# Reordering of the masked and adjacency matmuls within each attention accumulation group on TensorE

A Trainium2 kernel in raw Bass, reviewed for correctness before it was run.

## The reference

~~~python
import numpy as np
import jax
import jax.numpy as jnp
def _softmax(x, axis=-1):
    return jax.nn.softmax(x, axis=axis)
def _gelu(x):
    return jax.nn.gelu(x, approximate=True)
def _silu(x):
    return jax.nn.silu(x)
def _sigmoid(x):
    return jax.nn.sigmoid(x)
def _layernorm(x, axis=-1, eps=1e-05):
    m = jnp.mean(x, axis=axis, keepdims=True)
    v = jnp.var(x, axis=axis, keepdims=True)
    return (x - m) / jnp.sqrt(v + eps)
def _scatter_add(tgt, idx, src, axis=0):
    return tgt.at[idx].add(src)
def _segment_sum(src, seg, n):
    return jax.ops.segment_sum(src, seg, n)
kernel_name = 'mk_adj_ffn_d1_adj_r2_437445'
def setup_inputs(seed: int=0):
    np.random.seed(seed)
    _w = jnp.asarray
    def _rec_inputs():
        import jax
        import jax.numpy as jnp
        _gk = jax.random.key(seed)
        x = -0.0002928 + 1 * jax.random.normal(jax.random.fold_in(_gk, 1), (2048, 512), jnp.float32)
        _a = jax.random.bernoulli(jax.random.fold_in(_gk, 2), 0.0078125, (2048, 2048))
        _af = _a.astype(jnp.float32)
        adj = _af
        return (x, adj)
    x, adj = _rec_inputs()
    def _L0_gnn_setup():
        import jax, jax.numpy as jnp
        import numpy as np
        N = 2048
        D_IN = 512
        H = 16
        DH = D_IN // H
        ALPHA = 0.2
        MASK_VAL = -65500.0
        key = jax.random.key(seed)
        ks = jax.random.split(key, 7)
        x = jax.random.normal(ks[0], (N, D_IN), dtype=jnp.float32)
        adj = jax.random.randint(ks[1], (N, N), 0, 2).astype(jnp.float32)
        s = 1.0 / np.sqrt(D_IN)
        W_seq = jax.random.normal(ks[2], (D_IN, D_IN), dtype=jnp.float32) * s
        a1 = jax.random.normal(ks[3], (DH,), dtype=jnp.float32) / np.sqrt(DH)
        a2 = jax.random.normal(ks[4], (DH,), dtype=jnp.float32) / np.sqrt(DH)
        W_out = jax.random.normal(ks[5], (D_IN, D_IN), dtype=jnp.float32) * s
        b_out = jax.random.normal(ks[6], (D_IN,), dtype=jnp.float32) * 0.01
        return {'x': x, 'adj': adj, 'W_seq': W_seq, 'a1': a1, 'a2': a2, 'W_out': W_out, 'b_out': b_out}
    _L0_gnn_all = _L0_gnn_setup()
    _L0_gnn_in = {k: v for k, v in _L0_gnn_all.items() if k in ('W_seq', 'a1', 'a2', 'W_out', 'b_out')}
    del _L0_gnn_all
    def _L0_ffn_setup():
        import jax, jax.numpy as jnp
        import numpy as np
        DIM = 512
        LATENT = 256
        INTER = 256
        SHARED = 2048
        E = 8
        TOPK = 2
        NGROUP = 2
        TOPKG = 1
        NORM_TOPK = True
        SCALE = 1.0
        B, S = (2, 512)
        def relu2(x):
            r = jnp.maximum(x, 0.0)
            return r * r
        key = jax.random.key(seed)
        ks = jax.random.split(key, 8)
        def w(k, shape, std=0.02):
            return jax.random.normal(k, shape, dtype=jnp.float32) * std
        return {'x': jax.random.normal(ks[0], (B, S, DIM), dtype=jnp.float32), 'gate': w(ks[1], (E, DIM)), 'corr_bias': jnp.zeros((E,), jnp.float32), 'w1': w(ks[2], (E, INTER, LATENT)), 'w2': w(ks[3], (E, LATENT, INTER)), 'fc1_w': w(ks[4], (LATENT, DIM)), 'fc2_w': w(ks[5], (DIM, LATENT)), 'up_w': w(ks[6], (SHARED, DIM)), 'down_w': w(ks[7], (DIM, SHARED))}
    _L0_ffn_all = _L0_ffn_setup()
    _L0_ffn_in = {k: v for k, v in _L0_ffn_all.items() if k in ('gate', 'corr_bias', 'w1', 'w2', 'fc1_w', 'fc2_w', 'up_w', 'down_w')}
    del _L0_ffn_all
    return {'x': x, 'adj': adj, 'L0_gnn_W_seq': _L0_gnn_in['W_seq'], 'L0_gnn_a1': _L0_gnn_in['a1'], 'L0_gnn_a2': _L0_gnn_in['a2'], 'L0_gnn_W_out': _L0_gnn_in['W_out'], 'L0_gnn_b_out': _L0_gnn_in['b_out'], 'L0_ffn_gate': _L0_ffn_in['gate'], 'L0_ffn_corr_bias': _L0_ffn_in['corr_bias'], 'L0_ffn_w1': _L0_ffn_in['w1'], 'L0_ffn_w2': _L0_ffn_in['w2'], 'L0_ffn_fc1_w': _L0_ffn_in['fc1_w'], 'L0_ffn_fc2_w': _L0_ffn_in['fc2_w'], 'L0_ffn_up_w': _L0_ffn_in['up_w'], 'L0_ffn_down_w': _L0_ffn_in['down_w']}
def reference(x, adj, L0_gnn_W_seq, L0_gnn_a1, L0_gnn_a2, L0_gnn_W_out, L0_gnn_b_out, L0_ffn_gate, L0_ffn_corr_bias, L0_ffn_w1, L0_ffn_w2, L0_ffn_fc1_w, L0_ffn_fc2_w, L0_ffn_up_w, L0_ffn_down_w):
    import jax
    import jax.numpy as jnp
    def _L0_gnn_ref(x, adj, W_seq, a1, a2, W_out, b_out):
        import jax, jax.numpy as jnp
        import numpy as np
        N = 2048
        D_IN = 512
        H = 16
        DH = D_IN // H
        ALPHA = 0.2
        MASK_VAL = -65500.0
        seq = (x @ W_seq).reshape(N, H, DH)
        score1 = jnp.einsum('nhd,d->hn', seq, a1)
        score2 = jnp.einsum('nhd,d->hn', seq, a2)
        scores = score1[:, :, None] + score2[:, None, :]
        scores = jax.nn.leaky_relu(scores, negative_slope=ALPHA)
        scores = scores + (1.0 - adj)[None, :, :] * MASK_VAL
        attn = jax.nn.softmax(scores, axis=-1)
        hidden = jnp.einsum('hij,jhd->ihd', attn, seq).reshape(N, D_IN)
        hidden = hidden @ W_out + b_out
        return jax.nn.elu(hidden)
    def _L0_ffn_ref(x, gate, corr_bias, w1, w2, fc1_w, fc2_w, up_w, down_w):
        import jax, jax.numpy as jnp
        import numpy as np
        DIM = 512
        LATENT = 256
        INTER = 256
        SHARED = 2048
        E = 8
        TOPK = 2
        NGROUP = 2
        TOPKG = 1
        NORM_TOPK = True
        SCALE = 1.0
        B, S = (2, 512)
        def relu2(x):
            r = jnp.maximum(x, 0.0)
            return r * r
        Bv, Sv, D = x.shape
        xf = x.reshape(-1, D)
        N = xf.shape[0]
        scores = jax.nn.sigmoid(xf.astype(jnp.float32) @ gate.T)
        sfc = scores + corr_bias
        gs = E // NGROUP
        if NGROUP > 1:
            group_scores = jax.lax.top_k(sfc.reshape(N, NGROUP, gs), 2)[0].sum(-1)
            gidx = jax.lax.top_k(group_scores, TOPKG)[1]
            gmask = jnp.zeros((N, NGROUP), sfc.dtype).at[jnp.arange(N)[:, None], gidx].set(1.0)
            smask = jnp.repeat(gmask, gs, axis=1)
            sfc = jnp.where(smask > 0, sfc, 0.0)
        sel = jax.lax.top_k(sfc, TOPK)[1]
        top_scores = jnp.take_along_axis(scores, sel, axis=1)
        if NORM_TOPK:
            top_scores = top_scores / (top_scores.sum(-1, keepdims=True) + 1e-20)
        flat = sel.reshape(-1)
        perm = jnp.argsort(flat, stable=True)
        sorted_eid = flat[perm]
        scores_sorted = top_scores.reshape(-1)[perm]
        tok = perm // TOPK
        lat = xf @ fc1_w.T
        xs = lat[tok]
        out = jnp.zeros_like(xs)
        for e in range(E):
            he = relu2(xs @ w1[e].T) @ w2[e].T
            out = jnp.where((sorted_eid == e)[:, None], he, out)
        out = out * scores_sorted[:, None]
        comb = jnp.zeros((N, LATENT), out.dtype).at[tok].add(out)
        routed = comb @ fc2_w.T * SCALE
        shared = relu2(xf @ up_w.T) @ down_w.T
        return (routed + shared).reshape(Bv, Sv, D)
    x = x + _L0_gnn_ref(_layernorm(x, axis=-1), adj, L0_gnn_W_seq, L0_gnn_a1, L0_gnn_a2, L0_gnn_W_out, L0_gnn_b_out)
    x = x + _L0_ffn_ref(_layernorm(x, axis=-1)[None], L0_ffn_gate, L0_ffn_corr_bias, L0_ffn_w1, L0_ffn_w2, L0_ffn_fc1_w, L0_ffn_fc2_w, L0_ffn_up_w, L0_ffn_down_w)[0]
    return x
_drawn_inputs = setup_inputs
def setup_inputs(seed=0):
    import zlib
    import numpy as np
    out = dict(_drawn_inputs(seed))
    spreads = {'L0_ffn_corr_bias': (0.0, 0.8)}
    factors = {'L0_gnn_b_out': 6.335,
     'L0_ffn_gate': 8.0,
     'L0_ffn_w1': 8.0,
     'L0_ffn_w2': 8.0,
     'L0_ffn_fc1_w': 8.0,
     'L0_ffn_fc2_w': 8.0,
     'L0_ffn_up_w': 8.0,
     'L0_ffn_down_w': 8.0}
    for name, (base, spread) in spreads.items():
        noise = np.random.default_rng([zlib.crc32(name.encode()), seed]).standard_normal(out[name].shape)
        drawn = base * np.exp(spread * noise) if base else spread * noise
        out[name] = jnp.asarray(drawn.astype(out[name].dtype))
    for name, factor in factors.items():
        out[name] = (out[name] * factor).astype(out[name].dtype)
    return out
~~~

## The kernel before

This version passed the check below.

Parts that the change does not touch are left out, as marked.

~~~python
from contextlib import ExitStack
import concourse.bass as bass
from concourse import mybir
f32 = mybir.dt.float32
f16 = mybir.dt.float16
f8 = mybir.dt.float8e4
f32r = mybir.dt.float32r
u8 = mybir.dt.uint8
u32 = mybir.dt.uint32
i32 = mybir.dt.int32
ALU = mybir.AluOpType
ACT = mybir.ActivationFunctionType
AX = mybir.AxisListType
P = 128
N = 2048
D = 512
H = 16
DH = D // H
T = N // P
KD = D // P
W1 = DH + 1
WD = 2 * W1
WV = 2 * WD
IC = 1024
IT = IC // P
NIC = N // IC
MB = 4
AG = 4
UNITS = H * NIC
DVE_J = 6
E, LAT, INTER, SH = 8, 256, 256, 2048
TC = 512
NC_ = N // TC
TT = TC // P
KL, KI, FS = LAT // P, INTER // P, SH // P
STEPS = NC_ * FS
TILES = (2 * N + E * (P - 1)) // P
EARLY, LAGX = 12, 3
EPS = 1e-5
ALPHA = 0.2
STEEP = 2.0 ** 60
ONE8, MINUS8 = 56, 128
T_A = 12
VTOP = 2.0 ** 15
def build(nc, x, adjT, w_seqT, a_cols, a_mask, w_out, b_out, gateT, corr, w1T, w2T, fc1T, fc2T, upT, downT,
          ident_in, lower_in, tri_in, iota_in, out):
    s1_dram = nc.dram_tensor("s1_rows", (H, N), f32, kind="Internal").ap()
    x1_dram = nc.dram_tensor("x1_rows", (N, D), f32, kind="Internal").ap()
    xs_dram = nc.dram_tensor("sorted_latent_rows", (TILES * P, LAT), f32, kind="Internal").ap()
    y_dram = nc.dram_tensor("sorted_expert_rows", (TILES * P, LAT), f32, kind="Internal").ap()
    ctx = ExitStack()
    with ctx:
        def sem(name):
            return ctx.enter_context(nc.semaphore(name))
        bank = [ctx.enter_context(nc.psum_tensor(f"bank{i}", [P, 512], f32)) for i in range(8)]
        SB0 = -(-nc.sbuf_base // 32) * 32
        def place(name, off, shape, dt=f32):
            return nc.alloc_sbuf_tensor_at(name, [P] + shape, dt, offset=SB0 + 4 * off)[:]
        WORDS = (nc.sbuf_usable_end - SB0) // 4
        O_ARENA = T * H * W1
        hid_t = place("hid", 0, [O_ARENA])
        arena = place("arena", O_ARENA, [WORDS - O_ARENA])
        def at(off, words, dt=f32):
            v = arena[:, off - O_ARENA:off - O_ARENA + words]
            return v if dt == f32 else v.bitcast(dt)
        O_ADJ, O_V, O_M, O_VS, O_VT, O_S1B, O_SUM = O_ARENA, 16640, 24832, 41216, 43328, 44384, 46432
        O_SMALL = O_SUM + 4 * IT * WD
        adj8 = at(O_ADJ, 8192, f8).rearrange("p (j i) -> p j i", j=T)
        adjw = at(O_ADJ, 8192, u32).rearrange("p (j i) -> p j i", j=T)
        x_sb = at(O_M, 16384).rearrange("p (g s t d) -> p g s t d", g=2, s=2, t=T // 2)[:, :, 0, :, :]
        x_parts = place("x_parts", O_M, [2, 2, T // 2, KD, P], f32r)
        def raw_x(t):
            return x_sb[:, t // 8, t % 8, :]
        def xlo(t):
            return x_parts[:, t // 8, 0, t % 8, :, :]
        def xhi(t):
            return x_parts[:, t // 8, 1, t % 8, :, :]
        m8 = at(O_M, 16384, f8).rearrange("p (b j i) -> p b j i", b=MB, j=T)
        mu8 = at(O_M, 16384, u8).rearrange("p (b j i) -> p b j i", b=MB, j=T)
        mw = at(O_M, 16384, u32).rearrange("p (b j i) -> p b j i", b=MB, j=T)
        any_row = hid_t[:, 5 * IC:6 * IC]
        anyw = any_row.bitcast(u32).rearrange("p (j i) -> p j i", j=4)
        any8 = any_row.bitcast(f8).rearrange("p (j i) -> p j i", j=4)
        hid = hid_t.rearrange("p (t h c) -> p t h c", t=T, h=H)
        v_sb = at(O_V, T * D).rearrange("p (t d) -> p t d", t=T)
        vs = at(O_VS, 2112, f16).rearrange("p (b j c) -> p b j c", b=2, j=T)
        w_hi = place("w_high", N, [KD, D], f32r)
        w_lo = place("w_low", 3 * N, [KD, D], f32r)
        vtmp = at(O_VT, 1056).rearrange("p (j c) -> p j c", j=T)
        s1b = at(O_S1B, 2048).rearrange("p (b i) -> p b i", b=NIC)
        sums = at(O_SUM, 2 * IT * WD).rearrange("p (b t c) -> p b t c", b=2, t=IT)
        scaled = at(O_SUM + 2 * IT * WD, 2 * IT * WD).rearrange("p (b t c) -> p b t c", b=2, t=IT)
        sT = at(O_SUM, N)[0:4 * H, :]
        s1_rows = at(O_SUM, N)[0:H, :]
# ... lines 95 to 97 left out
        def small(words, dt=f32):
            top[0] += words
            assert top[0] <= WORDS
            return at(top[0] - words, words, dt)
        ident = small(P)
        ones16 = small(P // 2, f16)
# ... lines 104 to 131 left out
        O_SMALL_END = top[0]
# ... lines 133 to 149 left out
        X_BANK = [bank[0], bank[1], bank[5]]
        SEQ_BANK = [bank[2], bank[3]]
        WA_BANK = bank[7]
        ST_BANK = [bank[4], bank[7]]
        ROW_BANK = [bank[4], bank[5], bank[0], bank[1]]
        DEG_BANK = [bank[6], bank[7]]
        TOP_BANK = bank[6]
        X_GROUPS = ((0, 2), (2, 4), (4, 8), (8, 12), (12, 16))
        def x_group(t):
            return next(g for g, (a, b) in enumerate(X_GROUPS) if a <= t < b)
        def setup_loads(sp):
            for c in range(KD):
# ... lines 162 to 164 left out
            sp.wait_ge(st_copied, 6)
            sp.dma_start(s1_dram[0:2, 0:IC], s1_rows[0:2, 0:IC]).then_inc(s1_stored, 16)
            sp.wait_ge(s1_stored, 16)
            for k in range(2):
                sp.dma_start(s1b[:, k, :], s1_dram[k:k + 1, 0:IC].to_broadcast([P, IC])).then_inc(s1_staged[k], 16)
            sp.wait_ge(st_copied, 8)
            sp.dma_start(s1_dram[2:H, 0:IC], s1_rows[2:H, 0:IC]).then_inc(s1_stored, 16)
            sp.dma_start(s1_dram[:, IC:], s1_rows[:, IC:]).then_inc(s1_stored, 16)
            sp.wait_ge(s1_stored, 48)
        def setup_act(act):
# ... lines 175 to 238 left out
            nc.scalar.activation(nval, nval, ACT.Exp, scale=ALPHA).then_inc(exp_ready, 1)
            return copy_v
        def setup_pool(pool):
            nc.gpsimd.memset(inv_root, -0.5)
# ... lines 243 to 253 left out
            def load_adjacency(half):
                cols = slice(half * IC, (half + 1) * IC)
                for g in range(AG):
                    pool.dma_start(adj8[:, 4 * g:4 * g + 4, cols],
                                   adjT[512 * g:512 * g + 512, cols].rearrange("(j p) i -> p j i", p=P)
                                   ).then_inc(adj_loaded[half], 16)
# ... lines 260 to 270 left out
        def setup_dve(dve):
# ... lines 272 to 350 left out
            def any_neighbour(half):
                words = slice(half * IC // 4, (half + 1) * IC // 4)
                dve.wait_ge(adj_loaded[half], 16 * AG)
                if half:
# ... lines 355 to 391 left out
            any_neighbour(1)
            return apply_empty_rows
        def setup_pe(pe):
            terms = [(k, a, b) for k in range(KD) for a, b in ((0, 0), (0, 1), (1, 0))]
# ... lines 396 to 453 left out
            def spread_largest():
                pe.wait_ge(ones_ready, 1)
                pe.wait_ge(tops_ready, 3)
                nc.tensor.matmul(TOP_BANK[:, P:P + H], ones_h[0:H, :], topd[0:H, :], start=True, stop=True).then_inc(s_in_psum, 1)
            def degrees(half):
                pe.wait_ge(ones_ready, 1)
# ... lines 460 to 518 left out
        BROWS, BLOW = 64, 32
# ... lines 520 to 552 left out
        def normalise(pool, t):
            pool.wait_ge(rden_ready, 1 if t < IT else 2)
            if t == 2:
                pool.wait_ge(wo_low, 1)
# ... lines 557 to 572 left out
        def project_tile(pe, t):
            pe.wait_ge(ht_low, t + 1)
            if t >= 2:
                pe.wait_ge(pos_ready, t - 1)
            nc.tensor.matmul(bank[2 + t % 2][:, :], ones_r, bout_parts, start=True, stop=False)
            terms = [(k, a, b) for k in range(KD) for a, b in ((0, 0), (0, 1), (1, 0))]
            for n, (k, a, b) in enumerate(terms):
                last = nc.tensor.matmul(bank[2 + t % 2][:, :], hT[:, t % 2, a, k, :], wo_parts[:, b, k, :],
                                        start=False, stop=(n == len(terms) - 1))
            last.then_inc(y_in_psum, 1)
        PAIRS = H // 2
# ... lines 584 to 588 left out
        GROUPS = [(0, 3), (3, 3), (6, 2)]
        GROUP_OF = [(g, i - GROUPS[g][0]) for i in range(IT) for g in [min(i // 3, 2)]]
        with nc.Block() as block:
            @block.sync
            def _(sp):
                setup_loads(sp)
                def stage_s1(p, k):
                    sp.dma_start(s1b[:, k % 2, :],
                                 s1_dram[bass.ds(2 * p + k % 2, 1), (k // 2) * IC:(k // 2 + 1) * IC].to_broadcast([P, IC])
                                 ).then_inc(s1_staged[k % 2], 16)
                def body(p, last):
# ... lines 600 to 604 left out
                with sp.Fori(0, PAIRS - 1) as p:
                    body(p, False)
                body(PAIRS - 1, True)
                sp.wait_ge(ones_ready, 1)
                sp.dma_start(xs_dram.rearrange("(i p) c -> p i c", p=P),
# ... lines 610 to 618 left out
            def _(act):
# ... lines 620 to 629 left out
                def compare_rows(k, j0, j1):
                    for j in range(j0, j1):
                        last = nc.scalar.activation(m8[:, k, j, :], s1b[:, k % 2, :], ACT.Sigmoid,
                                                    bias=bias_now[:, k % 2, j:j + 1], scale=STEEP, saturate=False)
                    if j1 == T:
                        last.then_inc(act_compared, 1)
                def split_high(p, b):
                    act.wait_ge(prod_ready, 2 * p + b + 2)
                    nc.scalar.copy(vs[:, b, :, 0:WD], vtmp).then_inc(hi_copied, 1)
                def split_first(part, tiles):
                    act.wait_ge(prod_ready, part + 1)
                    nc.scalar.copy(vs[:, 0, tiles, 0:WD], vtmp[:, tiles, :]).then_inc(hi_copied, 1)
                def body(p, last):
                    for k in range(4):
# ... lines 644 to 677 left out
                with act.Fori(0, PAIRS - 1) as p:
                    body(p, False)
                act.wait_ge(wo_loaded, 16)
                act.wait_ge(c2_loaded, 48)
# ... lines 682 to 689 left out
            def _(dve):
# ... lines 691 to 697 left out
                def mask_own(p, k):
                    cols = slice((k // 2) * IC // 4, (k // 2 + 1) * IC // 4)
                    dve.wait_ge(dve_compared, 4 * p + k + 1)
                    nc.vector.tensor_tensor(mw[:, k, 0:DVE_J, :], mw[:, k, 0:DVE_J, :], adjw[:, 0:DVE_J, cols],
                                            ALU.bitwise_and).then_inc(own_masked, 1)
                def mask_acts(p, k):
                    cols = slice((k // 2) * IC // 4, (k // 2 + 1) * IC // 4)
                    dve.wait_ge(act_compared, 4 * p + k + 1)
                    dve.wait_ge(own_masked, 4 * p + k + 1)
# ... lines 707 to 715 left out
                def low_values(p, b):
                    dve.wait_ge(hi_copied, 2 * p + b + 2)
                    nc.vector.tensor_tensor(vs[:, b, :, WD:], vtmp, vs[:, b, :, 0:WD], ALU.subtract).then_inc(lo_ready, 1)
                def low_first(part, tiles):
                    dve.wait_ge(hi_copied, part + 1)
                    nc.vector.tensor_tensor(vs[:, 0, tiles, WD:], vtmp[:, tiles, :], vs[:, 0, tiles, 0:WD],
                                            ALU.subtract).then_inc(lo_ready, 1)
                def products_first(tiles):
                    n = tiles.stop - tiles.start
                    dve.wait_ge(v_copied, T)
                    for c, val in enumerate((bval, nval)):
                        nc.vector.tensor_tensor(vtmp[:, tiles, c * W1:c * W1 + DH], v_sb[:, tiles, 0:DH],
                                                val[:, tiles, 0:1].to_broadcast([P, n, DH]), ALU.mult)
                        last = nc.vector.tensor_copy(vtmp[:, tiles, c * W1 + DH:(c + 1) * W1], val[:, tiles, 0:1])
                    last.then_inc(prod_ready, 1)
                def split_low():
# ... lines 732 to 736 left out
                    nc.vector.tensor_copy(bout_parts[0:1, :], bout_high[0:1, :].bitcast(f32))
                    nc.vector.tensor_tensor(bout_parts[BLOW:BLOW + 1, :], bout_sb[BLOW:BLOW + 1, :],
                                            bout_high[BLOW:BLOW + 1, :].bitcast(f32), ALU.subtract)
                    nc.vector.tensor_scalar(ones_r, ident2, 0.0, 1.0, ALU.mult, ALU.add).then_inc(wo_low, 1)
                def body(p, last=False, first=False):
                    for k in range(4):
                        if last and k == 2:
                            dve.wait_ge(sums_free, UNITS)
                            nc.vector.reciprocal(rden[:, 0:IT, :], hid[:, 0:IT, :, DH]).then_inc(rden_ready, 1)
                            split_low()
                        if last and k == 3:
                            low_of_h(dve, 0)
                            low_of_h(dve, 1)
                        if k or not first:
                            dve.wait_ge(unit_in_psum, 4 * p + k + 1)
                            collect(p, k)
                        if not last:
                            if k >= 2:
                                low_values(p + 1, k % 2)
                            compare(p + 1, k)
                            mask_own(p + 1, k)
                        if k == 0:
                            mask_acts(p, 3)
                        elif not last:
                            mask_acts(p + 1, k - 1)
                dve.sem_inc(sums_ready, 2)
                dve.wait_ge(seq_in_psum, 8)
                compare(0, 0)
                mask_own(0, 0)
                compare(0, 1)
                mask_own(0, 1)
                mask_acts(0, 0)
                low_first(0, slice(0, T_A))
                products_first(slice(T_A, T))
                low_first(1, slice(T_A, T))
                compare(0, 2)
                mask_acts(0, 1)
                apply_empty_rows((2,))
                low_values(0, 1)
                apply_empty_rows((3,))
                mask_own(0, 2)
                dve.wait_ge(unit_in_psum, 1)
                collect(0, 0)
                mask_acts(0, 2)
                compare(0, 3)
                mask_own(0, 3)
                body(0, first=True)
                with dve.Fori(1, PAIRS - 1) as p:
                    body(p)
                body(PAIRS - 1, last=True)
            @block.gpsimd
            def _(pool):
                setup_pool(pool)
                def products(p, b, tiles=slice(0, T)):
                    h = 2 * p + b
                    vh = v_sb.rearrange("p t (h d) -> p t h d", h=H)[:, :, h, :]
                    n = tiles.stop - tiles.start
                    for c, val in enumerate((bval, nval)):
                        nc.gpsimd.tensor_tensor(vtmp[:, tiles, c * W1:c * W1 + DH], vh[:, tiles, :],
                                                val[:, tiles, bass.ds(h, 1)].to_broadcast([P, n, DH]), ALU.mult)
                        last = nc.gpsimd.tensor_copy(vtmp[:, tiles, c * W1 + DH:(c + 1) * W1], val[:, tiles, bass.ds(h, 1)])
                    last.then_inc(prod_ready, 1)
                def combine(p, k):
                    h = 2 * p + k % 2
                    tiles = slice((k // 2) * IT, (k // 2 + 1) * IT)
                    pool.wait_ge(sums_ready, 4 * p + k + 3)
                    for c in range(2):
                        last = nc.gpsimd.tensor_tensor(
                            scaled[:, k % 2, :, c * W1:(c + 1) * W1], sums[:, k % 2, :, c * W1:(c + 1) * W1],
                            coef[:, h, tiles, c:c + 1].to_broadcast([P, IT, W1]), ALU.mult)
                    last.then_inc(scaled_step, 1)
                    pool.wait_ge(scaled_step, 4 * p + k + 1)
                    nc.gpsimd.tensor_tensor(hid[:, tiles, h, :], scaled[:, k % 2, :, 0:W1],
                                            scaled[:, k % 2, :, W1:], ALU.add).then_inc(sums_free, 1)
                def body(p, first):
                    for k in range(4):
                        pool.wait_ge(dve_compared, 4 * p + k + 4)
                        if k or not first:
                            combine(p - (k == 0), (k - 1) % 4)
                        if k % 2 == 0:
                            pool.wait_ge(lo_ready, 2 * (p + 1) + k // 2 + 1)
                            products(p + 1, k // 2)
                pool.sem_inc(sums_free, 2)
                pool.wait_ge(bn_ready, 1)
                pool.wait_ge(v_copied, T_A)
                products(0, 0, slice(0, T_A))
                pool.wait_ge(v_copied, T)
                pool.wait_ge(lo_ready, 2)
                products(0, 1)
                body(0, True)
                with pool.Fori(1, PAIRS - 1) as p:
                    body(p, False)
                combine(PAIRS - 2, 3)
                combine(PAIRS - 1, 0)
                combine(PAIRS - 1, 1)
                normalise(pool, 0)
                normalise(pool, 1)
                combine(PAIRS - 1, 2)
                normalise(pool, 2)
                combine(PAIRS - 1, 3)
            @block.tensor
            def _(pe):
                setup_pe(pe)
                for p in range(PAIRS):
                    for k in range(4):
                        b = k % 2
                        if p == 0 and k == 0:
                            pe.wait_ge(lo_ready, 1)
                        elif k < 2:
                            pe.wait_ge(lo_ready, 2 * p + b + 2)
                        if p == PAIRS - 1 and k == 3:
                            pe.wait_ge(c2_loaded, 48)
                            transpose_h(pe, 0)
                            transpose_h(pe, 1)
                        pe.wait_ge(sums_ready, 4 * p + k + 1)
                        pe.wait_ge(m_ready, 4 * p + k + 1)
                        def products(i, tokens):
                            g, slot = GROUP_OF[i]
                            o = bank[3 * (k % 2) + g][:, slot * WV:(slot + 1) * WV]
                            od = o.rearrange("p (s c) -> p s c", s=2)[:, :, W1:WD]
                            for j in tokens:
                                last = nc.tensor.matmul(o, m8[:, k, j, i * P:(i + 1) * P], vs[:, b, j, :],
                                                        start=(j == 0), stop=(j == T - 1))
                                for ja in (tokens if j == tokens[0] else ()):
                                    nc.tensor.matmul(
                                        od, adj8[:, ja, (k // 2) * IC + i * P:(k // 2) * IC + (i + 1) * P],
                                        vs[:, b, ja, :].rearrange("p (s c) -> p s c", s=2)[:, :, W1:WD],
                                        start=False, stop=False, skip_group_check=True)
                            return last
                        ahead = [t0 for t0, n in GROUPS] if p == 0 and k == 0 else []
                        for i in ahead:
                            if i == ahead[-1]:
                                pe.wait_ge(v_copied, T - 1)
                            products(i, range(T_A))
                        if ahead:
                            pe.wait_ge(lo_ready, 2)
                        for i in ahead:
                            products(i, range(T_A, T))
                        for i in range(IT):
                            if i not in ahead:
                                last = products(i, range(T))
                        last.then_inc(unit_in_psum, 1)
                pe.wait_ge(wo_low, 1)
                pe.wait_ge(sums_ready, UNITS + 1)
                project_tile(pe, 0)
        def project_sync(sp):
            def store(t):
                sp.wait_ge(x1_ready, t + 1)
                sp.dma_start(x1_dram[t * P:(t + 1) * P, :], x1[:, t, :]).then_inc(
                    x1_stored if t < EARLY else x1_stored_late, 16)
            sp.wait_ge(zero_filled, 16)
            sp.dma_start(ident3, ident_in[:, :]).then_inc(late_consts, 16)
            sp.dma_start(tri, tri_in[:, :]).then_inc(late_consts, 16)
            sp.dma_start(corr_sb, corr[None, :].to_broadcast([P, E])).then_inc(late_consts, 16)
            sp.dma_start(lower_sb.rearrange("p e f -> p (e f)"), lower_in[None, :].to_broadcast([P, E * E])
                         ).then_inc(late_consts, 16)
            sp.dma_start(iota, iota_in[None, :].to_broadcast([P, TILES])).then_inc(late_consts, 16)
            for t in range(2, T):
                store(t - 2)
                sp.dma_start(xr[:, t % 2, :], x[t * P:(t + 1) * P, :]).then_inc(xr_loaded[t % 2], 16)
            sp.wait_ge(x1_stored, 16 * EARLY)
            sp.wait_ge(xn2_ready, EARLY)
            sp.dma_start(fc1_sb, fc1T.rearrange("(k p) l -> p k l", p=P)).then_inc(fc1_loaded, 16)
            for t in range(T - 2, T):
                store(t)
            sp.wait_ge(y_in_psum, T)
            sp.dma_start(acc_first, x1_dram[0:TC, :].rearrange("(t p) d -> p t d", p=P)).then_inc(x1_loaded[0], 16)
            sp.wait_ge(x1_stored_late, 16 * (T - EARLY))
        def project_act(act):
            half = FS // 2
            def elu_parts(t):
                act.wait_ge(y_in_psum, t + 1)
                if t >= 2:
                    act.wait_ge(x1_ready, t - 1)
                nc.scalar.activation(neg[:, t % 2, :], bank[2 + t % 2][:, :], ACT.Relu, scale=-1.0).then_inc(neg_step, 1)
                nc.scalar.activation(pos[:, t % 2, :], bank[2 + t % 2][:, :], ACT.Relu).then_inc(pos_ready, 1)
                act.wait_ge(neg_step, t + 1)
                nc.scalar.activation(neg[:, t % 2, :], neg[:, t % 2, :], ACT.Exp, scale=-1.0).then_inc(e_ready, 1)
            def norm(t):
                act.wait_ge(std2_ready, 3 * t + 3)
                if t >= 2:
                    act.wait_ge(xt2_in_psum, t - 1)
                nc.scalar.activation(xn2[:, t % 2, :], x1[:, t, :], ACT.Identity, bias=std2[:, t:t + 1],
                                     scale=rstd2[:, t:t + 1]).then_inc(xn2_ready, 1)
            def high_of_xt(t):
                act.wait_ge(xt2_in_psum, t + 1)
                nc.scalar.copy(xt[t // TT][:, 0, :, (t % TT) * P:(t % TT + 1) * P],
                               bank[4 + t % 2][:, :].rearrange("p (k n) -> p k n", k=KD)).then_inc(xth_copied, 1)
            for t in range(T):
                if 2 <= t + 1 < T:
                    copy_h(act, t + 1)
                elu_parts(t)
                if t == T - 2:
                    act.wait_ge(up_loaded, 16 * KD)
                    act.wait_ge(x1_stored, 16 * EARLY)
                    act.wait_ge(xn2_ready, EARLY)
                    high_a(act, 0)
                    high_a(act, 1)
                if t in (2, 4, 6, 8):
                    k = t // 2 - 1
                    act.dma_start(up_sb[:, k, :], upT[k * P:(k + 1) * P, :]).then_inc(up_loaded, 16)
                if t == 10:
                    act.dma_start(down_sb[:, 0:half, :], downT[0:half * P, :].rearrange("(f p) n -> p f n", p=P)
                                  ).then_inc(down_loaded[0], 16)
                if t >= LAGX:
                    high_of_xt(t - LAGX)
                if t >= 2:
                    norm(t - 2)
            act.dma_start(down_sb[:, half:, :], downT[half * P:, :].rearrange("(f p) n -> p f n", p=P)).then_inc(down_loaded[1], 16)
            norm(T - 2)
            relu(act, 0)
            high_of_xt(T - 3)
            norm(T - 1)
            high_a(act, 2)
            high_b(act, 0)
            relu(act, 1)
            high_h(act, 0)
            high_of_xt(T - 2)
            high_a(act, 3)
            high_b(act, 1)
            act.wait_ge(fc1_loaded, 16)
            act.wait_ge(x1_stored_late, 16 * (T - EARLY))
            act.wait_ge(xn2_ready, T)
            nc.scalar.copy(fcg[:, :, 0:LAT], fc1_sb)
            nc.scalar.copy(fcg[:, :, LAT:LAT + E], gate_sb).then_inc(fcg_high, 1)
            relu(act, 2)
            high_h(act, 1)
            high_of_xt(T - 1)
            high_a(act, 4)
            high_b(act, 2)
        def project_pool(pool):
            nc.gpsimd.memset(minus_one, -1.0)
            nc.gpsimd.memset(minus_half, -0.5).then_inc(ones_ready, 1)
            pool.wait_ge(ones_ready, 2)
            def root(t):
                pool.wait_ge(var2_ready, t + 1)
                nc.gpsimd.tensor_tensor(rstd2[:, t:t + 1], std2[:, t:t + 1], minus_half, ALU.pow).then_inc(std2_ready, 1)
                pool.wait_ge(std2_ready, 3 * t + 1)
                nc.gpsimd.tensor_tensor(std2[:, t:t + 1], mv2[:, t, 0:1], rstd2[:, t:t + 1], ALU.mult).then_inc(std2_ready, 1)
                pool.wait_ge(std2_ready, 3 * t + 2)
                nc.gpsimd.tensor_tensor(std2[:, t:t + 1], std2[:, t:t + 1], minus_one, ALU.mult).then_inc(std2_ready, 1)
            for t in range(T + 3):
                if t == 3:
                    normalise(pool, 3)
                if 3 <= t < T - 1:
                    normalise(pool, t + 1)
                if t >= 3:
                    root(t - 3)
# ... lines 985 to 1054 left out
        def spread(a, n):
            return a.rearrange("p (t o) -> p t o", o=1).to_broadcast([P, T, n])
        fc1_sb = place("fc1_sb", 0, [KD, LAT])
        sa = place("up_parts", 1024, [2, 2, KD, P], f32r)
        sb_ = place("down_parts", 3072, [2, 2, D], f32r)
        relu_sb = place("relu_sb", 5120, [2, TC])
        FCG = 2 * LAT + 2 * E
# ... lines 1062 to 1087 left out
        ORDER = (0, 1, 4, 5, 6, 7, 2, 3)
# ... lines 1089 to 1102 left out
        FINAL = (12, 13, 14, 15, 0, 1, 2, 3, 4, 5, 6, 7, 8, 9, 10, 11)
# ... lines 1104 to 1127 left out
        TERMS = ((0, 0), (0, 1), (1, 0))
# ... lines 1129 to 1176 left out
        def half_of(q):
            return ORDER[q // 2], q % 2
        with nc.Block() as block:
            @block.sync
# ... lines 1181 to 1252 left out
            def _(act):
# ... lines 1254 to 1301 left out
                def unit(s):
# ... lines 1303 to 1310 left out
                    if s == 3 * FS + 1:
                        return
                    high_b(act, s)
                    if 4 <= s < T + 4:
# ... lines 1315 to 1344 left out
            def _(dve):
# ... lines 1346 to 1350 left out
                def evict(c, tiles=range(TT)):
                    dve.wait_ge(x1_loaded[c % 2], 16 * (c // 2 + 1))
                    for t in tiles:
                        if t < TT - 1:
                            dve.wait_ge(ob_full, (TT - 1) * c + t + 1)
                        else:
                            dve.wait_ge(down_done, FS * (c + 1))
                        tt(accs[c][:, t, :], ob[t][:, :], accs[c][:, t, :], ALU.add).then_inc(acc_done, 1)
# ... lines 1359 to 1465 left out
                def finish_tile(f):
                    u = f - TT
                    if u < 0:
                        return
                    dve.wait_ge(fc2_in_psum, f + 1)
                    dve.wait_ge(base_loaded[u % 4], 16 * (u // 4 + 1))
                    tt(base[:, u % 4, :], bank[5][:, :], base[:, u % 4, :], ALU.add).then_inc(fin_done, 1)
                def unit(s):
# ... lines 1474 to 1486 left out
                    if s == 3 * FS + 1:
                        return
                    if s + 2 < STEPS:
                        low_a(dve, s + 2)
# ... lines 1491 to 1562 left out
            def _(pe):
                def latent(t):
                    pe.wait_ge(fcg_ready, 1)
                    if t < 2:
                        pe.wait_ge(xtl_ready, T - 1 + t)
                    else:
                        pe.wait_ge(lat_copied, t - 1)
                    b, cols = bank[4 + t % 2], slice((t % TT) * P, (t % TT + 1) * P)
                    for k in range(KD):
                        high, low = xt[t // TT][:, 0, k, cols], xt[t // TT][:, 1, k, cols]
                        if k < KD - 1:
                            nc.tensor.matmul(b[:, 0:LAT + 2 * E], high, fcg[:, k, 0:LAT + 2 * E], start=(k == 0), stop=False)
                        nc.tensor.matmul(b[:, 0:LAT], high, fcg[:, k, LAT + 2 * E:], start=False, stop=False,
                                         skip_group_check=True)
                        nc.tensor.matmul(b[:, 0:LAT + E], low, fcg[:, k, 0:LAT + E], start=False, stop=False,
                                         skip_group_check=True)
                    last = nc.tensor.matmul(b[:, 0:LAT + 2 * E], high, fcg[:, KD - 1, 0:LAT + 2 * E], start=False, stop=True)
                    last.then_inc(lat_in_psum, 1)
                def down(s):
# ... lines 1582 to 1584 left out
                    for t in range(TT):
# ... lines 1586 to 1589 left out
                        for a, b in TERMS:
                            last = nc.tensor.matmul(ob[t][:, :], hhl[:, s % 2, a, t * P:(t + 1) * P], sb_[:, s % 2, b, :],
                                                    start=(n == 0 and (a, b) == TERMS[0]),
                                                    stop=(n == FS - 1 and (a, b) == TERMS[-1]), skip_group_check=(c == 3))
                        if n == FS - 1 and t < TT - 1:
                            last.then_inc(ob_full, 1)
                    last.then_inc(down_done, 1)
                def ranks():
# ... lines 1598 to 1600 left out
                    m = chosen.rearrange("p t e -> p (t e)")
                    nc.tensor.matmul(bank[4][:, 0:P], tri, m, start=True, stop=True)
                    nc.tensor.matmul(bank[4][:, P:2 * P], ones_pp, m, start=True, stop=True).then_inc(rank_in_psum, 1)
                def transpose_xs(j):
                    pe.wait_ge(xs_loaded[j % 4], 16 * (j // 4 + 1))
# ... lines 1606 to 1610 left out
                def product(bank_, parts, weights, expert, w):
                    o = bank_[:, 0:LAT]
                    high, low = ([weights[:, bass.ds(expert, 1), w, k, h * LAT:(h + 1) * LAT] for k in range(2)] for h in range(2))
                    nc.tensor.matmul(o, parts[:, 0, 0, :], high[0], start=True, stop=False)
                    nc.tensor.matmul(o, parts[:, 0, 0, :], low[0], start=False, stop=False)
                    for k in range(2):
                        nc.tensor.matmul(o, parts[:, 1, k, :], high[k], start=False, stop=False)
                    nc.tensor.matmul(o, parts[:, 0, 1, :], high[1], start=False, stop=False)
                    return nc.tensor.matmul(o, parts[:, 0, 1, :], low[1], start=False, stop=True)
                def expert_up(j):
                    pe.wait_ge(xsT_ready, j + 1)
                    if j >= 2:
                        pe.wait_ge(eh_ready, j - 1)
                    else:
                        pe.wait_ge(acc_done, 2 * TT + j + 1)
                    product(UB[j % 2], xsT[:, j % 2], epair, expert_of[j], 0).then_inc(eup_in_psum, 1)
# ... lines 1627 to 1633 left out
                def expert_down(i):
                    pe.wait_ge(ehT_ready, i + 1)
                    if i >= 2:
                        pe.wait_ge(ey_ready, i - 1)
                    else:
                        pe.wait_ge(acc_done, 2 * TT + i + 3)
                    product(VB[i % 2], ehT[:, i % 2], epair, expert_of[i], 1).then_inc(ey_in_psum, 1)
# ... lines 1641 to 1649 left out
                def fc2(f):
# ... lines 1651 to 1654 left out
                    if u >= 1:
                        pe.wait_ge(fin_done, u)
                    o = ob[t - (T - TT)] if u < 0 else bank[5]
                    for n, (k, a, b) in enumerate([(k, a, b) for k in range(KL) for a, b in TERMS]):
                        last = nc.tensor.matmul(o[:, :], combT[:, j % 2, a, i, k, :], fc2_parts[:, b, k, :],
                                                start=(u >= 0 and n == 0), stop=(u >= 0 and n == KL * 3 - 1),
                                                skip_group_check=(u < 0))
                    last.then_inc(fc2_in_psum, 1)
                project_pe(pe)
# ... lines 1664 to 1699 left out
_INS = ["x", "adjT", "w_seqT", "a_cols", "a_mask", "w_out", "b_out", "gateT", "corr", "w1T", "w2T", "fc1T", "fc2T", "upT",
        "downT", "ident", "lower", "tri", "iota"]
def kernel(**inputs):
# ... lines 1703 to 1706 left out
    data = {
# ... lines 1708 to 1710 left out
        "a_cols": np.stack([np.tile(g["L0_gnn_a1"], P // DH), np.tile(g["L0_gnn_a2"], P // DH)], axis=1),
# ... lines 1712 to 1726 left out
    }
    nc = bacc.Bacc("TRN2", target_bir_lowering=False, num_devices=1)
    arrays, args = {}, []
    for name in _INS:
        a = np.ascontiguousarray(data[name])
        arrays[f"in_{name}"] = a
        args.append(nc.dram_tensor(f"in_{name}", a.shape, mybir.dt.from_np(a.dtype), kind="ExternalInput").ap())
    args.append(nc.dram_tensor("out_0", (N, D), f32, kind="ExternalOutput").ap())
    build(nc, *args)
    r = run_bass_kernel_spmd(nc, [arrays], core_ids=[0])
    return r.results[0]["out_0"]
~~~

## The change

In each attention unit, every tile `i` accumulates two kinds of matmul into one PSUM slot: the compare-mask product over all columns, and the adjacency product over the `nval` columns only. The change splits these into two helpers, `masked(j)` and `neighbours(j)`, and alternates them token tile by token tile instead of running every adjacency matmul straight after the first masked one. Tile 0 still opens the group with its masked matmul. Every later tile runs its adjacency product first, so that the masked product of the last tile closes the group and carries the semaphore.

~~~diff
--- before.py
+++ after.py
@@ -853,16 +853,23 @@
                         def products(i, tokens):
                             g, slot = GROUP_OF[i]
                             o = bank[3 * (k % 2) + g][:, slot * WV:(slot + 1) * WV]
                             od = o.rearrange("p (s c) -> p s c", s=2)[:, :, W1:WD]
+                            def masked(j):
+                                return nc.tensor.matmul(o, m8[:, k, j, i * P:(i + 1) * P], vs[:, b, j, :],
+                                                        start=(j == 0), stop=(j == T - 1))
+                            def neighbours(j):
+                                return nc.tensor.matmul(
+                                    od, adj8[:, j, (k // 2) * IC + i * P:(k // 2) * IC + (i + 1) * P],
+                                    vs[:, b, j, :].rearrange("p (s c) -> p s c", s=2)[:, :, W1:WD],
+                                    start=False, stop=False, skip_group_check=True)
                             for j in tokens:
-                                last = nc.tensor.matmul(o, m8[:, k, j, i * P:(i + 1) * P], vs[:, b, j, :],
-                                                        start=(j == 0), stop=(j == T - 1))
-                                for ja in (tokens if j == tokens[0] else ()):
-                                    nc.tensor.matmul(
-                                        od, adj8[:, ja, (k // 2) * IC + i * P:(k // 2) * IC + (i + 1) * P],
-                                        vs[:, b, ja, :].rearrange("p (s c) -> p s c", s=2)[:, :, W1:WD],
-                                        start=False, stop=False, skip_group_check=True)
+                                if j == 0:
+                                    masked(j)
+                                    neighbours(j)
+                                else:
+                                    neighbours(j)
+                                    last = masked(j)
                             return last
                         ahead = [t0 for t0, n in GROUPS] if p == 0 and k == 0 else []
                         for i in ahead:
                             if i == ahead[-1]:
~~~

## The check

The check is the build for the chip, then a run in the instruction-level simulator with its race detector on. The run must end, and the outputs must be finite and agree with the reference within bounds. The ways it can end:

A. it passes
B. a data race: two accesses to the same memory (SBUF, PSUM or DRAM) that nothing orders, a PSUM bank conflict among them
C. a semaphore race: a wait that different increments can meet, or an increment or clear that is not ordered with a wait and can change what the wait sees
D. deadlock or hang: instructions wait on each other for ever, whether the build finds the cycle, the simulator stops, or the run times out
E. NaN or inf turns up in an output or on the way
F. wrong values: finite, but they differ from the reference by more than the check allows
G. a read of memory that was never written or still holds another tile's data, or an access out of bounds
H. the build refuses the kernel: no space, an operand or instruction that the hardware rules do not allow, or a check of the builder such as low-precision accumulation
I. the chip stops the program with an error

## The review, before the run

The edit only permutes TensorE instructions inside `products(i, tokens)`. What matters is what the old order guaranteed: the group opener, the group closer, the carrier of the increment, the written-bits of the bank, and the waits in front.

**Opener and written-bits (highest risk).** `neighbours` always has `start=False`, so its columns must already be marked written or it overwrites. For `range(T)` and `range(T_A)` the first tile is `j == 0`. That branch runs `masked(0)` with `start=True` over all 132 columns of `o`, then `neighbours(0)` on the 66 columns of `od`. For `range(T_A, T)` the first instruction is now `neighbours(12)`, where it used to be `masked(12)`. The slot was opened by `masked(0)` of the earlier call, so the bits are set and it adds.

**Groups sharing a bank.** The Trainium skill's PSUM page says a starting matmul clears the bits of the whole 2 KiB bank on the quadrants it writes. A second start while a group is still open would therefore lose partial sums. `ahead` is `[0, 3, 6]`, one slot in each of banks 0, 1 and 2. Both halves of these three groups finish before tiles 1, 2, 4, 5 and 7 start. Later groups run one at a time over `range(T)`. A finished slot keeps its data when its bits are cleared, and nothing adds to it afterwards.

**Closer.** `stop=(j == T - 1)` is on `masked(15)`, which the else branch issues after `neighbours(15)`. No adjacency matmul follows the stop. `neighbours` keeps `skip_group_check=True`, so the group check sees the same masked sequence as before.

**Coverage.** Per slot there are still 16 masked and 16 adjacency matmuls, each `j` once: 0..11 and 12..15 in the split case, 0..15 otherwise. The operand slices match the old text with `ja` replaced by `j`.

**`last` and the semaphore.** `last` is assigned only in the else branch. Every token range used has a tile with `j > 0`, so it is always bound. `last.then_inc(unit_in_psum, 1)` takes the result for `i = 7`, which is `masked(15)` and the final matmul of the unit, as before. There is still one increment per unit, 32 in all, so DVE's waits of `4 * p + k + 1` are met unchanged. TensorE matmuls complete in program order, so this increment covers the adjacency reads too.

**Waits in front.** There is no wait inside `products`, before or after. The waits on `lo_ready`, `sums_ready`, `m_ready` and the `v_copied` wait for bank 2 (before `i == ahead[-1]`) stand at the same places. The first pass reads `vs` tiles 0..11 only. Tiles 12..15 are read after `pe.wait_ge(lo_ready, 2)`. Reads of `adj8`, `m8` and `vs` therefore lie between the same waits and the same increment, and no ordering edge is lost. `apply_empty_rows((2,))` and `((3,))` come before `mask_own(0, 2)` and `mask_acts(0, 2)` in DVE order. Unit (0,2) waits for its mask through `m_ready`, as before.

**Closures.** `masked` and `neighbours` capture `o`, `od`, `i`, `k`, `b` and are called at once in an unrolled Python loop, so late binding does no harm. Neither name hides anything used later in this block.

**Numerics.** The `nval` columns hold the difference between the masked and adjacency sums. The old order piled up the whole adjacency sum and then took it back. The new order offsets tile by tile, so intermediate values should not be larger. The change is fp32 rounding only. The one route to a visible error is an expert choice in the later top-k flipping on a near tie, which a rounding shift this small makes very unlikely.

**Build rules.** Shapes, dtypes, the strided `od` output and the instruction count are unchanged, and the previous version built with them.

The place that deserves the least trust is the `range(T_A, T)` resume, where a non-starting adjacency matmul comes first. It holds because nothing restarts banks 0, 1 or 2 between the two passes.

Chances: A 95%, B 1%, C 0.5%, D 0.5%, E 0.5%, F 1.5%, G 0.5%, H 0.4%, I 0.1%.

Forecast: A

## The result

The version passed the check. It also gave the right result on a Trainium2 chip.

## An earlier try

An earlier version of this change failed with a data race:

~~~text
PsumBankConflict: PSUM bank conflict (core 0): DVE READ(bank2) and the earlier PE WRITE(bank2) both use PSUM bank 2, partitions 0-31, and nothing orders them: the earlier instruction is PE instruction #626 and engine DVE is only synchronized with PE instructions through #625. Two engines may not access one 2048-byte PSUM bank within the same 32-partition quadrant at the same time, reads included and whether or not their bytes overlap (here partitions 0-127 on PE and 0-127 on DVE): the bank is one single-ported RAM per partition and the hardware does not arbitrate. On trn2 the NEFF runs to completion and NRT reports TRAINIUM_NC_ERROR_TYPE_PSUM_COLLISION (NRT_EXEC_COMPLETED_WITH_ERR, code 1004), a colliding read can return corrupted data and a colliding Activation or DVE write is mostly dropped; measured for every pairing of a PE write, an Activation read or write and a DVE read or write in one block, clean across quadrants and across banks. Order the two with a semaphore wait, or put them on different banks. (neuron-cc's scheduler fences such pairs, in a pass concourse does not run; Tile serializes the accesses to each PSUM bank.)
[cut]
~~~

From that version to this one:

~~~diff
--- before.py
+++ after.py
@@ -848,26 +848,33 @@
                             pe.wait_ge(c2_loaded, 48)
                             transpose_h(pe, 0)
                             transpose_h(pe, 1)
                         pe.wait_ge(sums_ready, 4 * p + k + 1)
                         pe.wait_ge(m_ready, 4 * p + k + 1)
                         def products(i, tokens):
                             g, slot = GROUP_OF[i]
                             o = bank[3 * (k % 2) + g][:, slot * WV:(slot + 1) * WV]
                             od = o.rearrange("p (s c) -> p s c", s=2)[:, :, W1:WD]
+                            def masked(j):
+                                return nc.tensor.matmul(o, m8[:, k, j, i * P:(i + 1) * P], vs[:, b, j, :],
+                                                        start=(j == 0), stop=(j == T - 1))
+                            def neighbours(j):
+                                return nc.tensor.matmul(
+                                    od, adj8[:, j, (k // 2) * IC + i * P:(k // 2) * IC + (i + 1) * P],
+                                    vs[:, b, j, :].rearrange("p (s c) -> p s c", s=2)[:, :, W1:WD],
+                                    start=False, stop=False, skip_group_check=True)
                             for j in tokens:
-                                last = nc.tensor.matmul(o, m8[:, k, j, i * P:(i + 1) * P], vs[:, b, j, :],
-                                                        start=(j == 0), stop=(j == T - 1))
-                                for ja in (j,):
-                                    nc.tensor.matmul(
-                                        od, adj8[:, ja, (k // 2) * IC + i * P:(k // 2) * IC + (i + 1) * P],
-                                        vs[:, b, ja, :].rearrange("p (s c) -> p s c", s=2)[:, :, W1:WD],
-                                        start=False, stop=False, skip_group_check=True)
+                                if j == 0:
+                                    masked(j)
+                                    neighbours(j)
+                                else:
+                                    neighbours(j)
+                                    last = masked(j)
                             return last
                         ahead = [t0 for t0, n in GROUPS] if p == 0 and k == 0 else []
                         for i in ahead:
                             if i == ahead[-1]:
                                 pe.wait_ge(v_copied, T - 1)
                             products(i, range(T_A))
                         if ahead:
                             pe.wait_ge(lo_ready, 2)
                         for i in ahead:
~~~

## Why

**The end of each unit is the place that decides.** DVE passes `dve.wait_ge(unit_in_psum, 4 * p + k + 1)` and then runs `collect(p, k)`, which, though its body is left out, must be what reads the three banks of the unit. TensorE meets that wait through one increment per unit, `last.then_inc(unit_in_psum, 1)`. The increment covers exactly the matmuls up to and including `last`. So `last` must be the final matmul of tile `i = 7`.

In the new code it is. For every `j` above 0 the else branch issues `neighbours(j)` and then `last = masked(j)`, so `masked(15)` of `i = 7` ends the unit. The Trainium skill's TensorE page says matmuls complete in program order, so one increment on the last of them covers all the earlier ones.

The earlier try shows the slip. It ran the masked matmul first for every tile, set `last` to it, and then ran the adjacency matmul through `for ja in (j,):`. For `j = 15` the adjacency matmul came after `last`, outside the increment.

The report fits this. TensorE instruction #626 is unordered, and DVE is only synchronized through #625. The bank is bank 2. `GROUP_OF` puts tile 7 in group 2, which is bank `3 * (k % 2) + 2`, so bank 2 for even `k`. The report shows no output values, so it says nothing of the values that try would have given. Between the two versions only the order inside `products` differs.

The version before the change was safe for the same reason. All adjacency matmuls of a call of `products` ran right after its first masked one, and the masked matmul of `j = 15` still closed the unit.

**The start of each unit keeps its own order.** The exception for `j == 0` matters because `neighbours` has `start=False`, while `masked(0)` carries `start=(j == 0)`. The Trainium skill's PSUM page says a starting matmul overwrites its own output and clears the written-bits of its whole bank on the quadrants it writes. Had `neighbours(0)` gone first, its product would have been lost under `masked(0)`. That order was not run.

**The resumed groups** begin with `neighbours(12)`, a matmul without a start. Tiles 0, 3 and 6 lie one to a bank in banks 0, 1 and 2. Between their passes over `range(T_A)` and `range(T_A, T)` the only `start=True` matmuls are their own openers, so their bits stay set. Had another tile of the same bank started in between, the partial sum would have been overwritten. That was not run either. The operands of tiles 12 to 15 are read after `pe.wait_ge(lo_ready, 2)`, as before.

**Reuse of the banks** is unchanged. Unit `u = 4 * p + k` waits for `sums_ready` of `u + 1`. DVE seeds that semaphore with `dve.sem_inc(sums_ready, 2)`. Given one increment per collect, unit `u`, from 2 on, starts only after unit `u - 2`, the last unit to use its three banks, has been collected. The body of `collect` is among the left-out lines, so that increment is inferred; `combine` waiting for `4 * p + k + 3` agrees with it.

**Numerics.** The same 32 products enter each slot in another fp32 order. The check and the chip run both agree with the reference. How large the rounding shift is, and how near the expert choice lies to a tie, is not shown.

## On a chip

The chip run gave the right result, so the new order of the sums gave no visible error there. The same PSUM page also says that near the edge of an overlap a colliding read can return wrong data without raising an error. The claim that no conflict exists therefore rests on the code's order of matmul, increment and wait, and on the race detector, more than on one good chip run.

## The review in hindsight

The forecast was right. The deciding step was: "`last.then_inc(unit_in_psum, 1)` takes the result for `i = 7`, which is `masked(15)` and the final matmul of the unit, as before." Together with "TensorE matmuls complete in program order", it closes the very gap through which the earlier try failed.

The ranking of risk put the tail below the opener. The opener came first, and "The place that deserves the least trust is the `range(T_A, T)` resume". The earlier try shows that the tail was a delicate place too: one matmul after `last` was enough for a bank conflict.

The paragraph headed "Closer" argues from `stop`, the issue order and the group check. None of these by itself orders DVE's read; the increment with DVE's wait does, and the increment was treated two paragraphs later. There the coverage was credited with the adjacency reads of SBUF, and the PSUM writes that DVE's `collect` depends on were not named. The conclusion stands, since the same increment covers both.

## What to carry to other kernels

When matmuls of one accumulation group are reordered, find the instruction that carries the completion increment and check that no matmul into a bank the reader uses comes after it in program order without first waiting for that reader to finish. The stop flag does not order a reader; here the increment and the wait do. At the other end, check that the starting matmul still comes first in its slot, and that nothing else starts in the same bank while the group is open.
